# A change to a kernel

A Trainium2 kernel in raw Bass. Each change is traced through the code before it is run; then its result is given, and at the end why.

## The inputs

From the reference program:

~~~python
kernel_name = 'mk_adj_preln_d4_adj_r2_a4d994'
~~~

The reference program's inputs, by name, type and shape:

~~~text
x: float32 [16, 512, 128]
adj: float32 [512, 512]
L0_gnn_alpha_train: float32 [512]
L0_gnn_w: float32 [128, 128]
L0_gnn_d: float32 [128]
L0_gnn_fc_in_w: float32 [128, 128]
L0_gnn_fc_in_b: float32 [128]
L1_gnn_W: float32 [128, 128]
L1_gnn_b_lin: float32 [128]
L1_gnn_b: float32 [128]
L2_gnn_W1: float32 [256, 128]
L2_gnn_b1: float32 [256]
L2_gnn_g1: float32 [256]
L2_gnn_be1: float32 [256]
L2_gnn_W2: float32 [128, 256]
L2_gnn_b2: float32 [128]
L2_gnn_g2: float32 [128]
L2_gnn_be2: float32 [128]
L3_gnn_Wg0: float32 [128, 128]
L3_gnn_bg0: float32 [128]
L3_gnn_Wg1: float32 [128, 128]
L3_gnn_bg1: float32 [128]
L3_gnn_Wih: float32 [4, 512, 128]
L3_gnn_Whh: float32 [4, 512, 128]
L3_gnn_bih: float32 [4, 512]
L3_gnn_bhh: float32 [4, 512]
~~~

## The kernel

This version passes the check below. Parts that the changes do not touch are left out, as marked.

~~~python
from contextlib import ExitStack
from math import comb
import concourse.bass as bass
from concourse import mybir
from concourse.alu_op_type import AluOpType as ALU
ACT = mybir.ActivationFunctionType
AX = mybir.AxisListType
F32 = mybir.dt.float32
F32R = mybir.dt.float32r
P = 128
STEPS = 8
DT = 1.0 / STEPS
# ... lines 13 to 15 left out
SPLIT = 3
PAIR = 2
class Split:
    def __init__(self, hi, lo):
        self.hi, self.lo = hi, lo
    def __getitem__(self, key):
        return Split(self.hi[key], self.lo[key])
    def view(self, pattern, **sizes):
        return Split(self.hi.rearrange(pattern, **sizes), self.lo.rearrange(pattern, **sizes))
def as_f32(ap):
    return ap.bitcast(F32)
def split_matmul(pe, out, w, x, start, stop, shared=False):
    pe.matmul(out, w.hi, x.hi, start=start, stop=False, skip_group_check=shared)
    pe.matmul(out, w.hi, x.lo, start=False, stop=False, skip_group_check=shared)
    return pe.matmul(out, w.lo, x.hi, start=False, stop=stop, skip_group_check=shared)
def wait_some(eng, sem, value):
    if not isinstance(value, int) or value > 0:
        eng.wait_ge(sem, value)
def apart(eng, passed):
    eng.sem_inc(passed)
def build(nc, x, adj, alpha, w, d, fc_w, fc_b, l1_w, l1_blin, l1_b, w1, b1, g1, be1, w2, b2, g2, be2,
          wg0, bg0, wg1, bg1, wih, whh, bih, bhh, out):
    B, N, D = x.shape
    KT = N // P
    PAIRS = B // PAIR
    HID = w1.shape[0] // P
# ... lines 42 to 44 left out
    x_rows = x.rearrange("b (k p) d -> b p k d", p=P)
    out_rows = out.rearrange("b (k p) d -> b p k d", p=P)
    top = ExitStack()
    with top:
        def sb(ctx, name, shape, dt=F32):
            return ctx.enter_context(nc.sbuf_tensor(name, shape, dt))[:]
        def sb_split(ctx, name, shape):
            return Split(sb(ctx, name + "_hi", shape, F32R), sb(ctx, name + "_lo", shape, F32R))
        def sem(name):
            return top.enter_context(nc.semaphore(name))
        bank_a = [top.enter_context(nc.psum_tensor(f"bank_a{i}", [P, 512], F32))[:] for i in range(4)]
        bank_b = [top.enter_context(nc.psum_tensor(f"bank_b{i}", [P, 512], F32))[:] for i in range(4)]
# ... lines 57 to 88 stand in the diff
            last = dve.bn_stats(self.stats[:, t, :], self.tile(X, pair, k, b))
# ... lines 90 to 129 stand in the diff
        x0_hi, x0_lo = sem("x0_hi"), sem("x0_lo")
        def round_x0(act, i):
            act.wait_ge(ln0.has_rows, i + 1)
            act.activation(x0.hi[:, :, :, :], rows[:, :, :, :], ACT.Relu).then_inc(x0_hi, 1)
        def rest_of_x0(dve, i):
            dve.wait_ge(x0_hi, i + 1)
            flat = "p k b d -> p (k b d)"
            dve.scalar_tensor_tensor(x0.lo[:, :, :, :].rearrange(flat), rows[:, :, :, :].rearrange(flat), 0.0,
                                     as_f32(x0.hi[:, :, :, :]).rearrange(flat), ALU.max, ALU.subtract).then_inc(x0_lo, 1)
        with ExitStack() as tmp:
# ... lines 140 to 156 left out
            ones_f = sb(tmp, "ones_f", [P, P])
# ... lines 158 to 187 left out
            def _(pool):
                pool.memset(pow_half[:, :], -0.5)
                pool.memset(ident[:, :], 0.0).then_inc(has_ident, 1)
                pool.wait_ge(has_ident, 1)
                pool.affine_select(out=ident[:, :], in_=ident[:, :], compare_op=ALU.not_equal, fill=1.0,
                                   base=0, pattern=[[-1, P]], channel_multiplier=1).then_inc(has_ident, 1)
                ln0.scales(pool, pow_half, 0)
# ... lines 195 to 262 left out
            def _(dve):
                done = [0]
                def link(ins):
                    done[0] += 1
                    ins.then_inc(link_s, 1)
                    dve.wait_ge(link_s, done[0])
# ... lines 269 to 321 left out
                for f in range(KT, 3 * KT):
# ... lines 323 to 350 left out
                    if f == 2 * KT + 1:
                        dve.wait_ge(r_hi, 1)
                        dve.tensor_tensor(R.lo[:, :, :], r_sum[:, :, :], as_f32(R.hi[:, :, :]), ALU.subtract)
# ... lines 354 to 368 stand in the diff
        h_rows = hn_t.view("p b (k d) -> p b k d", k=KT)
        ln1 = Norm(sb, ctx, sem, passed, "ln1", rows, KT)
        a_filled, a_hi, a_drained = sem("a_filled"), sem("a_hi"), sem("a_drained")
        b_filled, b_hi, b_drained, b_full = sem("b_filled"), sem("b_hi"), sem("b_drained"), sem("b_full")
        has_xb, has_neg, has_mask, has_probs = sem("has_xb"), sem("has_neg"), sem("has_mask"), sem("has_probs")
        has_inv, o_filled, o_drained = sem("has_inv"), sem("out_filled"), sem("out_drained")
        A, A_BANKS, A_SPLITS = 18, 3, 10
        C, C_BANKS, C_SPLITS = 24, 4, 14
        banks_0, banks_1, bank_out = bank_a[:3], [bank_a[3]] + bank_b[:3], bank_b[3]
# ... lines 378 to 386 stand in the diff
                def c_slot(j, f):
                    pe.wait_ge(b_drained, C * j + f + 1)
                    return banks_1[f % C_BANKS]
                def transpose_tiles(bank, tiles):
                    for k, tile in enumerate(tiles):
                        last = pe.transpose(bank[:, k * P:(k + 1) * P], tile, ident[:, :])
                    return last
# ... lines 394 to 449 left out
                def attend(j, b):
                    bank = c_slot(j, OUT[b])
# ... lines 452 to 455 left out
                def out_transposes(j, b):
                    pe.wait_ge(b_drained, C * j + OUT[b] + C_BANKS + 1)
                    pe.wait_ge(o_drained, PAIR * j + b + 1)
# ... lines 459 to 469 stand in the diff
                        project(j)
                    if zero:
# ... lines 472 to 475 left out
                        g_transposes(i, 2)
                    if one:
# ... lines 478 to 485 stand in the diff
                        score(j, 1)
                        attend(j, 0)
                    if zero:
                        g_term(i, 0)
# ... lines 490 to 495 stand in the diff
                        attend(j, 1)
# ... lines 497 to 502 left out
            def _(act):
# ... lines 504 to 515 left out
                def project(j):
                    for b in range(PAIR):
                        act.wait_ge(b_filled, C * j + 2 + b + 1)
                        bank = banks_1[2 + b]
                        act.activation(h_full[:, b, :], bank[:, :], ACT.Identity, bias=blin_col[:, 0:1]).then_inc(b_full, 1)
                        act.activation(h_t.hi[:, b, :], bank[:, :], ACT.Identity, bias=blin_col[:, 0:1]).then_inc(b_hi, 1)
                def exponentials(j, b):
                    for nt in range(KT):
                        act.wait_ge(has_neg, 2 * KT * j + KT * b + nt + 1)
                        act.activation(probs[:, nt, :], scores[:, nt, :], ACT.Exp, bias=neg_max[:, b, nt:nt + 1], scale=-1.0,
                                       accum_out=row_sum[:, b, nt:nt + 1]).then_inc(has_probs, 1)
# ... lines 527 to 534 stand in the diff
                    if one:
# ... lines 536 to 541 stand in the diff
                    if one:
# ... lines 543 to 547 left out
                    if one:
                        project(j)
                        for b in range(PAIR):
# ... lines 551 to 556 stand in the diff
                        ln0.normalise(act, X, i + 1, i + 1)
                        act.wait_ge(a_filled, A * i + 6)
                        round_x0(act, i + 1)
                    if one:
# ... lines 561 to 569 stand in the diff
                turn(PAIRS - 1, True, True, False)
                turn(PAIRS, False, True, False)
            @block.gpsimd
            def _(pool):
                def add_b(j):
                    pool.wait_ge(ln1.has_rows, j + 1)
                    for b in range(PAIR):
# ... lines 577 to 593 stand in the diff
                    dve.wait_ge(a_hi, A_SPLITS * i + f + 1)
                    q, b = power_of(f)
                    bank = banks_0[f % A_BANKS]
                    if q == 0:
                        ins = dve.scalar_tensor_tensor(x_t.lo[:, q, b, :], bank[:, :], 0.0, as_f32(x_t.hi[:, q, b, :]),
# ... lines 599 to 659 left out
                def attention_rows(j, b):
# ... lines 661 to 664 left out
                    for nt in range(KT):
                        xs = X[:, nt, bass.ds(PAIR * j + b, 1), :].rearrange("p a d -> p (a d)")
# ... lines 667 to 677 stand in the diff
                    if one:
# ... lines 679 to 693 left out
                    if zero:
# ... lines 695 to 706 stand in the diff
                        softmax(j, 1)
# ... lines 708 to 712 left out
                    if one:
                        attention_rows(j, 0)
# ... lines 715 to 723 stand in the diff
                    dve.engine_nop().then_inc(b_drained, 1)
                dve.engine_nop().then_inc(o_drained, 1)
                dve.wait_ge(x_in, 16 * (B - PAIR))
                turn(0, True, False, True)
                with dve.Fori(1, PAIRS - 1) as i:
# ... lines 729 to 746 stand in the diff
        mv = sb(ctx, "mv", [P, 3, 2])
# ... lines 748 to 852 stand in the diff
            has_mv, has_bvar, has_brstd, has_bn, bn_link = sem("bn_mv"), sem("bn_var_s"), sem("bn_rstd_s"), sem("bn_done"), sem("bn_link")
            Y = PAIR * HID
            def columns(dve, turn, first, mvs, stats, scale_shift, gamma, beta, n):
# ... lines 856 to 866 left out
            with nc.Block() as block:
                @block.tensor
                def _(pe):
# ... lines 870 to 891 left out
                    product(PAIRS - 1)
# ... lines 893 to 900 stand in the diff
                        for b in range(PAIR):
                            act.wait_ge(agg_filled, PAIR * i + b + 1)
                            act.activation(agg_t.hi[:, b, :], bank_a[PAIR * s + b][:, :], ACT.Copy).then_inc(agg_hi, 1)
# ... lines 904 to 916 left out
                    for s in range(2):
# ... lines 918 to 925 stand in the diff
                def _(dve):
                    def split_f(i, s):
                        dve.wait_ge(f_hi, i + 1)
# ... lines 929 to 934 stand in the diff
                            dve.tensor_tensor(agg_t.lo[:, b, :], bank_a[PAIR * s + b][:, :], as_f32(agg_t.hi[:, b, :]),
                                              ALU.subtract).then_inc(agg_drained, 1)
# ... lines 937 to 954 stand in the diff
                    for i in range(PAIRS - 4, PAIRS):
                        turn(i, i % 2, i + 2 < PAIRS, i + 3 < PAIRS)
                    dve.wait_ge(y_stats, Y * PAIRS)
                    columns(dve, 1, 0, mv[:, 0:HID, :], [stats1[:, a, :, :].rearrange("p b s -> p (b s)") for a in range(HID)],
                            bn1, g1_col[:, :], be1_col[:, :], HID)
# ... lines 960 to 966 stand in the diff
            def hidden(j, a):
                return Y1[:, a, bass.ds(j, 1), :].rearrange("p a n -> p (a n)")
            with nc.Block() as block:
                @block.tensor
                def _(pe):
                    def product(j, s):
                        pe.wait_ge(z_lo_0, j + 1)
# ... lines 974 to 980 stand in the diff
                    with pe.Fori(1, B // RING) as t:
                        for s in range(RING):
                            product(RING * t + s, s)
                @block.scalar
                def _(act):
# ... lines 986 to 1004 left out
                def _(pool):
                    with pool.Fori(0, B // RING) as t:
# ... lines 1007 to 1013 stand in the diff
                def _(dve):
                    def split_z(j, s):
# ... lines 1016 to 1027 stand in the diff
                        dve.bn_stats(stats2[:, bass.ds(j, 1), :].rearrange("p a s -> p (a s)"),
                                     Y2[:, bass.ds(j, 1), :].rearrange("p a n -> p (a n)")).then_inc(y_stats, 1)
# ... lines 1030 to 1043 left out
def phase_c(nc, sb, sb_split, sem, passed, bank_a, bank_b, X, ident, pow_half, at, Y2, bn2,
# ... lines 1045 to 1048 left out
    UNITS = [(1, 0, 0, 1), (1, 0, 1, 2)] + [(p, t, 0, PAIR) for p in range(2, SKIP + 1) for t in range(p)]
    gates_of = lambda t: (INPUT, CELL, OUTPUT) if t == 0 else (INPUT, CELL, FORGET, OUTPUT)
    before = [sum(len(gates_of(u[1])) for u in UNITS[:n]) for n in range(len(UNITS) + 1)]
# ... lines 1052 to 1079 left out
                def _(sp):
                    with nc.allow_non_contiguous_dma(reason="parameter columns"):
                        sp.dma_start(raw[:, 0:SKIP, :, :], wih.rearrange("l (g p) h -> p l g h", p=P)).then_inc(params_in, 16)
                        sp.dma_start(raw[:, SKIP:2 * SKIP - 1, :, :],
                                     whh[1:SKIP].rearrange("l (g p) h -> p l g h", p=P)).then_inc(params_in, 16)
                        sp.dma_start(wg_raw[:, 0, :], wg0).then_inc(params_in, 16)
                        sp.dma_start(wg_raw[:, 1, :], wg1).then_inc(params_in, 16)
                        sp.dma_start(bg_raw[:, 0, :], bg0.partition_broadcast(P)).then_inc(params_in, 16)
                        sp.dma_start(bg_raw[:, 1, :], bg1.partition_broadcast(P)).then_inc(params_in, 16)
                        for l in range(SKIP):
                            sp.dma_start(bih_col[:, l, :], bih[l].rearrange("(g p) -> p g", p=P)).then_inc(params_in, 16)
                            sp.dma_start(bhh_col[:, l, :], bhh[l].rearrange("(g p) -> p g", p=P)).then_inc(params_in, 16)
# ... lines 1092 to 1144 left out
                self.rows = sb(ctx, n + "rows", [P, PAIR, KT, D])
# ... lines 1146 to 1157 left out
                self.hi = sem(n + "hi")
                self.drained = sem(n + "drained")
                self.f_hi = sem(n + "f_hi")
                self.f_lo = sem(n + "f_lo")
# ... lines 1162 to 1166 left out
                self.kept = sem(n + "kept")
# ... lines 1168 to 1178 left out
        def columns(unit, q=None):
# ... lines 1180 to 1254 left out
                def turn(u, ahead):
                    if ahead:
                        for s in streams:
                            s.ln.scales(pool, pow_half, u + 1)
                    for s, n in ORDER:
                        if n in later:
                            lstm_product(s, u, n)
# ... lines 1262 to 1469 left out
            def _(sp):
                with sp.Fori(0, GROUPS) as u:
                    for s in streams:
                        for b in range(PAIR):
                            sp.wait_ge(s.x_done, PAIR * u + b + 2)
                            at_b = PAIR * (STREAMS * u + s.number) + b
                            sp.dma_start(out_rows[bass.ds(at_b, 1)].rearrange("a p k d -> p k (a d)"),
                                         X[:, :, bass.ds(at_b, 1), :].rearrange("p k a d -> p k (a d)")).then_inc(s.stored, 16)
                for s in streams:
                    sp.wait_ge(s.stored, 16 * PAIR * GROUPS)
# ... lines 1480 to 1502 left out
~~~

## The check

Each version is built for the chip and then run in the instruction-level simulator with its race detector on. The run must end, and the outputs must be finite and agree with the reference within bounds. A version can fail by a data race, a semaphore race, a deadlock, NaN or inf, wrong values, a read of memory that it has not written, or a refusal by the build. The simulator fills memory that was never written with NaN and refuses most reads of bytes that still belong to an earlier tile.

## Change 1, to the kernel above

~~~diff
--- before.py
+++ after.py
@@ -57,32 +57,45 @@
         X = sb(top, "X", [P, KT, B, D])
         ident = sb(top, "ident", [P, P])
         pow_half = sb(top, "pow_half", [P, 8])
+        bn2 = sb(top, "bn2", [P, 2])
         passed = sem("passed")
-        adj_rows = sb(top, "adj_rows", [P, KT, N])
-        phase_a(nc, sb, sb_split, sem, passed, bank_a, bank_b, X, ident, pow_half, adj_rows, x_rows, adj,
-                alpha, w, d, fc_w, fc_b, l1_w, l1_blin, l1_b, B, N, D, KT, PAIRS)
         at = sb_split(top, "at", [P, KT, N])
         Y2 = sb(top, "Y2", [P, B, N])
-        bn2 = sb(top, "bn2", [P, 2])
-        phase_b(nc, sb, sb_split, sem, passed, bank_a, bank_b, X, ident, pow_half, adj_rows, at, Y2, bn2,
-                w1, b1, g1, be1, w2, b2, g2, be2, B, N, D, KT, PAIRS, HID)
+        with ExitStack() as middle:
+            ah_t = sb_split(middle, "ah_t", [P, KT, N])
+            m1 = sb_split(middle, "m1", [P, KT, N])
+            layer2 = dict(w1_t=m1[:, 2, 0:2 * P], w2_t=m1[:, 3, 0:2 * D].view("p (a d) -> p a d", a=2), agg_t=m1[:, 0:PAIR, :],
+                          b1_col=sb(middle, "b1_col", [P, HID]), g1_col=sb(middle, "g1_col", [P, HID]),
+                          be1_col=sb(middle, "be1_col", [P, HID]), out_cols=sb(middle, "out_cols", [P, 3]))
+            ln2 = Norm(sb, middle, sem, passed, "ln2", None, KT, PAIRS)
+            phase_a(nc, sb, sb_split, sem, passed, bank_a, bank_b, X, ident, pow_half, [None, m1, ah_t, at], Y2, ln2, layer2,
+                    x_rows, adj, alpha, w, d, fc_w, fc_b, l1_w, l1_blin, l1_b, w1, b1, g1, be1, w2, b2, g2, be2,
+                    B, N, D, KT, PAIRS, HID)
+            phase_b(nc, sb, sb_split, sem, passed, bank_a, bank_b, X, pow_half, ah_t, Y2, bn2, ln2, layer2,
+                    B, N, D, KT, PAIRS, HID)
         phase_c(nc, sb, sb_split, sem, passed, bank_a, bank_b, X, ident, pow_half, at, Y2, bn2,
                 wg0, bg0, wg1, bg1, wih, whh, bih, bhh, out_rows, B, N, D, KT, PAIRS, SKIP, GATES)
 class Norm:
-    def __init__(self, sb, ctx, sem, passed, name, rows, KT):
+    def __init__(self, sb, ctx, sem, passed, name, rows, KT, kept=1):
         self.passed = passed
-        self.stats = sb(ctx, name + "_stats", [P, PAIR * KT, 6])
-        self.mv = sb(ctx, name + "_mv", [P, PAIR * KT, 2])
-        self.var = sb(ctx, name + "_var", [P, PAIR * KT])
-        self.neg_mean = sb(ctx, name + "_neg_mean", [P, PAIR * KT])
-        self.rstd = sb(ctx, name + "_rstd", [P, PAIR * KT])
-        self.shift = sb(ctx, name + "_shift", [P, PAIR * KT])
+        self.kept = kept
+        self.width = PAIR * KT
+        self.stats = sb(ctx, name + "_stats", [P, self.width, 6])
+        self.mv = sb(ctx, name + "_mv", [P, self.width, 2])
+        self.var = sb(ctx, name + "_var", [P, self.width])
+        self.neg_mean = sb(ctx, name + "_neg_mean", [P, self.width])
+        self.rstd = sb(ctx, name + "_rstd", [P, kept * self.width])
+        self.shift = sb(ctx, name + "_shift", [P, kept * self.width])
         self.rows = rows
         self.tiles = [(k, b) for k in range(KT) for b in range(PAIR)]
         self.has_stats, self.has_mv, self.has_var = sem(name + "_has_stats"), sem(name + "_has_mv"), sem(name + "_has_var")
         self.has_rstd, self.has_shift, self.has_rows = sem(name + "_has_rstd"), sem(name + "_has_shift"), sem(name + "_has_rows")
     def tile(self, X, pair, k, b):
         return X[:, k, bass.ds(pair * PAIR + b, 1), :].rearrange("p a d -> p (a d)")
+    def of_turn(self, part, n):
+        return part[:, :] if self.kept == 1 else part[:, bass.ds(n * self.width, self.width)]
+    def of_tile(self, part, n, t):
+        return part[:, t:t + 1] if self.kept == 1 else part[:, bass.ds(n * self.width + t, 1)]
     def statistics(self, dve, X, pair, n):
         apart(dve, self.passed)
         for t, (k, b) in enumerate(self.tiles):
@@ -90,40 +103,49 @@
         last.then_inc(self.has_stats, 1)
         dve.wait_ge(self.has_stats, n + 1)
         apart(dve, self.passed)
-        for t in range(len(self.tiles)):
+        for t in range(self.width):
             last = dve.bn_aggr(self.mv[:, t, :], self.stats[:, t, :])
         last.then_inc(self.has_mv, 1)
         dve.wait_ge(self.has_mv, n + 1)
         dve.tensor_scalar(self.neg_mean[:, :], self.mv[:, :, 0], -1.0, None, ALU.mult)
         dve.tensor_scalar(self.var[:, :], self.mv[:, :, 1], LN_EPS, None, ALU.add).then_inc(self.has_var, 1)
     def scales(self, pool, pow_half, n):
+        rstd = self.of_turn(self.rstd, n)
         pool.wait_ge(self.has_var, n + 1)
-        pool.tensor_tensor(self.rstd[:, :], self.var[:, :], pow_half[:, :], ALU.pow).then_inc(self.has_rstd, 1)
+        pool.tensor_tensor(rstd, self.var[:, :], pow_half[:, :], ALU.pow).then_inc(self.has_rstd, 1)
         pool.wait_ge(self.has_rstd, n + 1)
-        pool.tensor_tensor(self.shift[:, :], self.neg_mean[:, :], self.rstd[:, :], ALU.mult).then_inc(self.has_shift, 1)
+        pool.tensor_tensor(self.of_turn(self.shift, n), self.neg_mean[:, :], rstd, ALU.mult).then_inc(self.has_shift, 1)
     def normalise(self, act, X, pair, n):
         act.wait_ge(self.has_shift, n + 1)
         for t, (k, b) in enumerate(self.tiles):
             last = act.activation(self.rows[:, k, b, :], self.tile(X, pair, k, b), ACT.Identity,
-                                  bias=self.shift[:, t:t + 1], scale=self.rstd[:, t:t + 1])
+                                  bias=self.of_tile(self.shift, n, t), scale=self.of_tile(self.rstd, n, t))
         last.then_inc(self.has_rows, 1)
-    def normalise_dve(self, dve, X, pair, n):
+    def normalise_dve(self, dve, X, pair, n, rows=None):
+        rows = self.rows if rows is None else rows
         dve.wait_ge(self.has_shift, n + 1)
         for t, (k, b) in enumerate(self.tiles):
-            last = dve.tensor_scalar(self.rows[:, k, b, :], self.tile(X, pair, k, b),
-                                     self.rstd[:, t:t + 1], self.shift[:, t:t + 1], ALU.mult, ALU.add)
+            last = dve.tensor_scalar(rows[:, k, b, :], self.tile(X, pair, k, b),
+                                     self.of_tile(self.rstd, n, t), self.of_tile(self.shift, n, t), ALU.mult, ALU.add)
         last.then_inc(self.has_rows, 1)
-def phase_a(nc, sb, sb_split, sem, passed, bank_a, bank_b, X, ident, pow_half, adj_rows, x_rows, adj,
-            alpha, w, d, fc_w, fc_b, l1_w, l1_blin, l1_b, B, N, D, KT, PAIRS):
+def phase_a(nc, sb, sb_split, sem, passed, bank_a, bank_b, X, ident, pow_half, m_t, scratch, ln2, layer2,
+            x_rows, adj, alpha, w, d, fc_w, fc_b, l1_w, l1_blin, l1_b, w1, b1, g1, be1, w2, b2, g2, be2,
+            B, N, D, KT, PAIRS, HID):
     ctx = ExitStack()
     with ctx:
-        m_t = [None] + [sb_split(ctx, f"m{i}_t", [P, KT, N]) for i in (1, 2, 3)]
+        m1, ah_t, at = m_t[1:]
+        w1_t, w2_t = layer2["w1_t"], layer2["w2_t"]
+        adj_rows = sb(ctx, "adj_rows", [P, KT, N])
+        scores = scratch[:, 0:KT, :]
+        probs = scratch[:, KT:2 * KT, :]
+        g_full = scratch[:, 8:8 + PAIR, :]
+        rows = scratch[:, 10:12, :].rearrange("p a n -> p (a n)").rearrange("p (k b d) -> p k b d", k=KT, b=PAIR)
+        g_bias = scratch[:, 12:12 + SPLIT, :]
+        out_t = scratch[:, 15, :]
         R = sb_split(ctx, "R", [P, STEPS + 1, D])
-        g_bias = sb(ctx, "g_bias", [P, SPLIT, N])
         w_l1 = sb_split(ctx, "w_l1", [P, D])
         blin_col = sb(ctx, "blin_col", [P, 1])
         b_row = sb(ctx, "b_row", [P, D])
-        rows = sb(ctx, "rows", [P, KT, PAIR, D])
         x0 = sb_split(ctx, "x0", [P, KT, PAIR, D])
         ln0 = Norm(sb, ctx, sem, passed, "ln0", rows, KT)
         x_in, x_first_in, adj_in, small_in = sem("x_in"), sem("x_first_in"), sem("adj_in"), sem("small_in")
@@ -354,15 +376,25 @@
                     if f == 2 * KT + 2:
                         rest_of_x0(dve, 0)
         x_t = sb_split(ctx, "x_t", [P, SPLIT, PAIR, N])
-        g_full = sb(ctx, "g_full", [P, PAIR, N])
         g_rows = sb_split(ctx, "g_rows", [P, PAIR, KT, D])
         hn_t = sb_split(ctx, "hn_t", [P, PAIR, N])
         h_t = sb_split(ctx, "h_t", [P, PAIR, N])
-        scores = sb(ctx, "scores", [P, KT, N])
         h_full = scores
-        probs = sb(ctx, "probs", [P, KT, N])
         probs_t = sb_split(ctx, "probs_t", [P, KT, N])
-        out_t = sb(ctx, "out_t", [P, N])
+        w1_raw = sb(ctx, "w1_raw", [P, HID, D])
+        w2_raw = sb(ctx, "w2_raw", [P, HID * P])
+        diag = sb(ctx, "diag", [P, KT])
+        deg = sb(ctx, "deg", [P, KT])
+        rows_sum = sb(ctx, "rows_sum", [P, KT])
+        cols_sum = sb(ctx, "cols_sum", [P, KT])
+        dinv = sb(ctx, "dinv", [P, KT])
+        diag_dinv = g_bias[:, 0, :].rearrange("p (k n) -> p k n", k=KT)
+        ones_f = g_bias[:, 1, 0:P]
+        dinv_row = g_bias[:, 2, :]
+        l2_params_in = sem("l2_params_in")
+        l_filled, l_hi, l_drained = sem("l2s_filled"), sem("l2s_hi"), sem("l2s_drained")
+        l_scaled, l_lo, l_ones = sem("l2s_scaled"), sem("l2s_lo"), sem("l2s_ones")
+        has_deg, has_dinv, has_diag_dinv, has_dinv_row, link_l2 = sem("has_deg"), sem("has_dinv"), sem("has_diag_dinv"), sem("has_dinv_row"), sem("l2_link")
         neg_max = sb(ctx, "neg_max", [P, PAIR, KT])
         row_sum = sb(ctx, "row_sum", [P, PAIR, KT])
         inv_sum = sb(ctx, "inv_sum", [P, PAIR, KT])
@@ -378,9 +410,37 @@
         SCORES, PROBS, OUT = (6, 14), (10, 19), (18, 23)
         def power_of(f):
             return (0, f) if f < 2 else ((f - 2) % 2 + 1, (f - 2) // 2)
+        W_FILL, DINV_FILL, SCALED = 4, 5, 6
         with nc.Block() as block:
+            @block.sync
+            def _(sp):
+                with nc.allow_non_contiguous_dma(reason="parameter columns"):
+                    sp.dma_start(w1_raw[:, :, :], w1.rearrange("(a p) d -> p a d", p=P)).then_inc(l2_params_in, 16)
+                    sp.dma_start(w2_raw[:, :], w2).then_inc(l2_params_in, 16)
+                    for name, src in (("b1_col", b1), ("g1_col", g1), ("be1_col", be1)):
+                        sp.dma_start(layer2[name][:, :], src.rearrange("(a p) -> p a", p=P)).then_inc(l2_params_in, 16)
+                    for n, src in enumerate((b2, g2, be2)):
+                        sp.dma_start(layer2["out_cols"][:, n:n + 1], src.rearrange("(p a) -> p a", a=1)).then_inc(l2_params_in, 16)
             @block.tensor
             def _(pe):
+                def adj_transposes(fills):
+                    for f in fills:
+                        if f >= A_BANKS:
+                            pe.wait_ge(l_drained, f - A_BANKS + 1)
+                        transpose_tiles(banks_0[f % A_BANKS],
+                                        [adj_rows[:, nt, (f % SCALED) * P:(f % SCALED + 1) * P] for nt in range(KT)]).then_inc(l_filled, 1)
+                def weight_transposes():
+                    pe.wait_ge(l2_params_in, 8 * 16)
+                    pe.wait_ge(l_drained, W_FILL - A_BANKS + 1)
+                    transpose_tiles(banks_0[W_FILL % A_BANKS], [w1_raw[:, a, :] for a in range(HID)]
+                                    + [w2_raw[:, a * P:(a + 1) * P] for a in range(HID)]).then_inc(l_filled, 1)
+                def dinv_by_column():
+                    pe.wait_ge(has_diag_dinv, 1)
+                    pe.wait_ge(l_drained, DINV_FILL - A_BANKS + 1)
+                    for k in range(KT):
+                        last = pe.matmul(banks_0[DINV_FILL % A_BANKS][:, k * P:(k + 1) * P], ones_f, diag_dinv[:, k, :],
+                                         start=True, stop=True)
+                    last.then_inc(l_filled, 1)
                 def a_slot(i, f):
                     pe.wait_ge(a_drained, A * i + f + 1)
                     return banks_0[f % A_BANKS]
@@ -459,11 +519,17 @@
                     transpose_tiles(bank_out, [out_t[:, k * P:(k + 1) * P] for k in range(KT)]).then_inc(o_filled, 1)
                 def turn(i, zero, one):
                     j = i - 1
+                    final = not zero
                     if zero:
                         x0_transposes(i)
                         m_powers(i, 0)
+                    if final:
+                        pe.wait_ge(a_drained, A * i + A_BANKS)
+                        adj_transposes(range(0, A_BANKS))
                     if one:
                         in_transposes(j)
+                    if final:
+                        adj_transposes(range(A_BANKS, KT))
                     if zero:
                         m_powers(i, 1)
                     if one:
@@ -478,8 +544,13 @@
                         score(j, 0)
                     if zero:
                         g_term(i, 1)
+                    if final:
+                        weight_transposes()
+                        dinv_by_column()
                     if one:
                         probs_transposes(j, 0)
+                    if final:
+                        adj_transposes(range(SCALED, SCALED + 2))
                     if zero:
                         g_transposes(i, 1)
                     if one:
@@ -490,6 +561,8 @@
                     if one:
                         out_transposes(j, 0)
                         probs_transposes(j, 1)
+                    if final:
+                        adj_transposes(range(SCALED + 2, SCALED + KT))
                     if zero:
                         g_transposes(i, 0)
                     if one:
@@ -527,8 +600,26 @@
                 def round_probs(j, b):
                     for kt in range(KT):
                         c_round(j, PROBS[b] + kt, probs_t.hi[:, kt, :])
+                def adj_round(fills):
+                    for f in fills:
+                        act.wait_ge(l_filled, f + 1)
+                        act.activation(at.hi[:, f, :], banks_0[f % A_BANKS][:, :], ACT.Copy).then_inc(l_hi, 1)
+                def weights_round():
+                    act.wait_ge(l_filled, W_FILL + 1)
+                    bank = banks_0[W_FILL % A_BANKS]
+                    act.activation(w1_t.hi, bank[:, 0:HID * P], ACT.Copy)
+                    act.activation(w2_t.hi.rearrange("p a d -> p (a d)"), bank[:, HID * P:2 * HID * P], ACT.Copy).then_inc(l_hi, 1)
+                    act.wait_ge(l_filled, DINV_FILL + 1)
+                    act.activation(dinv_row, banks_0[DINV_FILL % A_BANKS][:, :], ACT.Copy).then_inc(has_dinv_row, 1)
+                def scaled_round(ks):
+                    for k in ks:
+                        act.wait_ge(l_scaled, k + 1)
+                        act.activation(ah_t.hi[:, k, :], g_full[:, k % 2, :], ACT.Copy, scale=dinv[:, k:k + 1]).then_inc(l_hi, 1)
                 def turn(i, zero, one, ahead):
                     j = i - 1
+                    final = not zero
+                    if final:
+                        adj_round(range(0, A_BANKS))
                     if zero:
                         power_round(i, 0)
                         power_round(i, 1)
@@ -536,6 +627,8 @@
                         if zero:
                             act.wait_ge(x0_lo, i + 1)
                         ln1.normalise(act, X, j, j)
+                    if final:
+                        adj_round(range(A_BANKS, KT))
                     if zero:
                         power_round(i, 2)
                         power_round(i, 3)
@@ -551,6 +644,8 @@
                             c_round(j, 4 + b, hn_t.hi[:, b, :])
                     if zero:
                         g_round(i, 2)
+                    if final:
+                        weights_round()
                     if one:
                         exponentials(j, 0)
                     if ahead:
@@ -561,9 +656,13 @@
                         round_probs(j, 0)
                     if zero:
                         g_round(i, 1)
+                    if final:
+                        scaled_round(range(0, 2))
                     if one:
                         exponentials(j, 1)
                         round_probs(j, 1)
+                    if final:
+                        scaled_round(range(2, KT))
                 turn(0, True, False, True)
                 with act.Fori(1, PAIRS - 1) as i:
                     turn(i, True, True, True)
@@ -577,17 +676,22 @@
                         xs = X[:, :, bass.ds(PAIR * j + b, 1), :].rearrange("p k a d -> p k (a d)")
                         last = pool.tensor_tensor(xs, xs, b_row[:, :].unsqueeze(1).to_broadcast([P, KT, D]), ALU.add)
                     last.then_inc(has_xb, 1)
-                def turn(i, one, ahead):
+                def turn(i, one, ahead, final=False):
                     if one:
                         ln1.scales(pool, pow_half, i - 1)
                         add_b(i - 1)
+                    if final:
+                        pool.wait_ge(has_deg, 1)
+                        pool.tensor_tensor(dinv[:, :], deg[:, :], pow_half[:, 0:KT], ALU.pow).then_inc(has_dinv, 1)
                     if ahead:
                         ln0.scales(pool, pow_half, i + 1)
+                    if one:
+                        ln2.scales(pool, pow_half, i - 1)
                 turn(0, False, True)
                 with pool.Fori(1, PAIRS - 1) as i:
                     turn(i, True, True)
                 turn(PAIRS - 1, True, False)
-                turn(PAIRS, True, False)
+                turn(PAIRS, True, False, True)
             @block.vector
             def _(dve):
                 def power_rest(i, f):
@@ -667,11 +771,55 @@
                         last = dve.scalar_tensor_tensor(xs, bank_out[:, nt * D:(nt + 1) * D], inv_sum[:, b, nt:nt + 1],
                                                         xs, ALU.mult, ALU.add)
                     last.then_inc(o_drained, 1)
+                def degrees():
+                    for f in range(KT):
+                        dve.wait_ge(l_hi, f + 1)
+                        dve.tensor_reduce(cols_sum[:, f:f + 1], banks_0[f % A_BANKS][:, :], AX.X, ALU.add)
+                        dve.tensor_tensor(at.lo[:, f, :], banks_0[f % A_BANKS][:, :], as_f32(at.hi[:, f, :]), ALU.subtract).then_inc(l_drained, 1)
+                        if f == A_BANKS - 1:
+                            dve.tensor_reduce(rows_sum[:, :], adj_rows[:, :, :], AX.X, ALU.add)
+                            for k in range(KT):
+                                dve.tensor_tensor_reduce(diag_dinv[:, k, :], adj_rows[:, k, k * P:(k + 1) * P], ident[:, :], 1.0, 0.0,
+                                                         ALU.mult, ALU.add, diag[:, k:k + 1])
+                    dve.wait_ge(l_drained, KT)
+                    dve.scalar_tensor_tensor(deg[:, :], rows_sum[:, :], 1.0, cols_sum[:, :], ALU.add, ALU.add).then_inc(link_l2, 1)
+                    dve.wait_ge(link_l2, 1)
+                    dve.tensor_tensor(deg[:, :], deg[:, :], diag[:, :], ALU.subtract).then_inc(has_deg, 1)
+                def weights_rest():
+                    dve.memset(ones_f, 1.0)
+                    dve.wait_ge(has_dinv, 1)
+                    for k in range(KT):
+                        last = dve.tensor_scalar(diag_dinv[:, k, :], ident[:, :], dinv[:, k:k + 1], None, ALU.mult)
+                    last.then_inc(has_diag_dinv, 1)
+                    dve.wait_ge(l_hi, W_FILL + 1)
+                    bank = banks_0[W_FILL % A_BANKS]
+                    dve.tensor_tensor(w1_t.lo, bank[:, 0:HID * P], as_f32(w1_t.hi), ALU.subtract)
+                    flat = "p a d -> p (a d)"
+                    dve.tensor_tensor(w2_t.lo.rearrange(flat), bank[:, HID * P:2 * HID * P], as_f32(w2_t.hi).rearrange(flat),
+                                      ALU.subtract).then_inc(l_drained, 1)
+                def scaled(ks):
+                    for k in ks:
+                        t = g_full[:, k % 2, :]
+                        if k == 0:
+                            dve.wait_ge(has_dinv_row, 1)
+                            dve.engine_nop().then_inc(l_drained, 1)
+                        dve.wait_ge(l_filled, SCALED + k + 1)
+                        dve.tensor_tensor(t, banks_0[(SCALED + k) % A_BANKS][:, :], dinv_row, ALU.mult).then_inc(l_drained, 1)
+                        dve.wait_ge(l_drained, SCALED + k + 1)
+                        dve.scalar_tensor_tensor(t[:, k * P:(k + 1) * P], ident[:, :], dinv[:, k:k + 1], t[:, k * P:(k + 1) * P],
+                                                 ALU.mult, ALU.add).then_inc(l_scaled, 1)
+                    for k in ks:
+                        dve.wait_ge(l_hi, W_FILL + 1 + k + 1)
+                        dve.scalar_tensor_tensor(ah_t.lo[:, k, :], g_full[:, k % 2, :], dinv[:, k:k + 1], as_f32(ah_t.hi[:, k, :]),
+                                                 ALU.mult, ALU.subtract)
                 def turn(i, zero, one, ahead):
                     j = i - 1
+                    final = not zero
                     if one:
                         dve.wait_ge(a_drained, A * i + A_BANKS)
                         ln1.statistics(dve, X, j, j)
+                    if final:
+                        degrees()
                     if zero:
                         for f in range(4):
                             power_rest(i, f)
@@ -695,12 +843,16 @@
                         g_rest(i, 2)
                     if ahead:
                         ln0.statistics(dve, X, i + 1, i + 1)
+                    if final:
+                        weights_rest()
                     if one:
                         softmax(j, 0)
                     if zero:
                         g_full_of(i, 1)
                     if one:
                         rest_of_probs(j, 0)
+                    if final:
+                        scaled(range(0, 2))
                     if zero:
                         g_rest(i, 1)
                     if one:
@@ -715,9 +867,13 @@
                         rest_of_probs(j, 1)
                     if zero:
                         residual(i)
+                    if final:
+                        scaled(range(2, KT))
                     if one:
                         attention(j, 1)
                         attention_rows(j, 1)
+                        dve.wait_ge(o_drained, PAIR * j + PAIR + 1)
+                        ln2.statistics(dve, X, j, j)
                 for _ in range(A_BANKS):
                     dve.engine_nop().then_inc(a_drained, 1)
                 for _ in range(C_BANKS):
@@ -729,18 +885,13 @@
                     turn(i, True, True, True)
                 turn(PAIRS - 1, True, True, False)
                 turn(PAIRS, False, True, False)
-def phase_b(nc, sb, sb_split, sem, passed, bank_a, bank_b, X, ident, pow_half, adj_rows, at, Y2, bn2,
-            w1, b1, g1, be1, w2, b2, g2, be2, B, N, D, KT, PAIRS, HID):
+def phase_b(nc, sb, sb_split, sem, passed, bank_a, bank_b, X, pow_half, ah_t, Y2, bn2, ln2, layer2,
+            B, N, D, KT, PAIRS, HID):
+    w1_t, w2_t, agg_t = layer2["w1_t"], layer2["w2_t"], layer2["agg_t"]
+    b1_col, g1_col, be1_col, out_cols = layer2["b1_col"], layer2["g1_col"], layer2["be1_col"], layer2["out_cols"]
     ctx = ExitStack()
     with ctx:
         Y1 = sb(ctx, "Y1", [P, HID, B, N])
-        ah_t = sb_split(ctx, "ah_t", [P, KT, N])
-        w1_t = sb_split(ctx, "w1_t", [P, HID * P])
-        w2_t = sb_split(ctx, "w2_t", [P, HID, D])
-        b1_col = sb(ctx, "b1_col", [P, HID])
-        g1_col = sb(ctx, "g1_col", [P, HID])
-        be1_col = sb(ctx, "be1_col", [P, HID])
-        out_cols = sb(ctx, "out_cols", [P, 3])
         bn1 = sb(ctx, "bn1", [P, HID, 2])
         stats1 = sb(ctx, "stats1", [P, HID, B, 6])
         stats2 = sb(ctx, "stats2", [P, B, 6])
@@ -748,105 +899,8 @@
         bn_var = sb(ctx, "bn_var", [P, 4])
         bn_rstd = sb(ctx, "bn_rstd", [P, 4])
         with ExitStack() as tmp:
-            w1_raw = sb(tmp, "w1_raw", [P, HID, D])
-            w2_raw = sb(tmp, "w2_raw", [P, HID * P])
-            loops = sb(tmp, "loops", [P, KT, N])
-            diag = sb(tmp, "diag", [P, KT])
-            junk = sb(tmp, "junk", [P, KT, P])
-            deg = sb(tmp, "deg", [P, KT])
-            rows_sum = sb(tmp, "rows_sum", [P, KT])
-            cols_sum = sb(tmp, "cols_sum", [P, KT])
-            dinv = sb(tmp, "dinv", [P, KT])
-            params_in = sem("l2_params_in")
-            s_filled, s_hi, s_drained = sem("l2s_filled"), sem("l2s_hi"), sem("l2s_drained")
-            has_deg, has_dinv, has_loops, link_s = sem("has_deg"), sem("has_dinv"), sem("has_loops"), sem("l2_link")
-            with nc.Block() as block:
-                @block.sync
-                def _(sp):
-                    with nc.allow_non_contiguous_dma(reason="parameter columns"):
-                        sp.dma_start(w1_raw[:, :, :], w1.rearrange("(a p) d -> p a d", p=P)).then_inc(params_in, 16)
-                        sp.dma_start(w2_raw[:, :], w2).then_inc(params_in, 16)
-                        for dst, src in ((b1_col, b1), (g1_col, g1), (be1_col, be1)):
-                            sp.dma_start(dst[:, :], src.rearrange("(a p) -> p a", p=P)).then_inc(params_in, 16)
-                        for n, src in enumerate((b2, g2, be2)):
-                            sp.dma_start(out_cols[:, n:n + 1], src.rearrange("(p a) -> p a", a=1)).then_inc(params_in, 16)
-                @block.gpsimd
-                def _(pool):
-                    pool.wait_ge(has_deg, 1)
-                    pool.tensor_tensor(dinv[:, :], deg[:, :], pow_half[:, 0:KT], ALU.pow).then_inc(has_dinv, 1)
-                @block.tensor
-                def _(pe):
-                    banks = bank_a + bank_b
-                    for f in range(4):
-                        for nt in range(KT):
-                            last = pe.transpose(banks[f][:, nt * P:(nt + 1) * P], adj_rows[:, nt, f * P:(f + 1) * P], ident[:, :])
-                        last.then_inc(s_filled, 1)
-                    pe.wait_ge(params_in, 8 * 16)
-                    for a in range(HID):
-                        last = pe.transpose(banks[4][:, a * P:(a + 1) * P], w1_raw[:, a, :], ident[:, :])
-                    last.then_inc(s_filled, 1)
-                    for a in range(HID):
-                        last = pe.transpose(banks[5][:, a * P:(a + 1) * P], w2_raw[:, a * P:(a + 1) * P], ident[:, :])
-                    last.then_inc(s_filled, 1)
-                    pe.wait_ge(has_loops, KT)
-                    for f in range(6, 10):
-                        pe.wait_ge(s_drained, max(f - 7, 1))
-                        for nt in range(KT):
-                            last = pe.transpose(banks[f % 8][:, nt * P:(nt + 1) * P],
-                                                loops[:, nt, (f - 6) * P:(f - 5) * P], ident[:, :])
-                        last.then_inc(s_filled, 1)
-                @block.scalar
-                def _(act):
-                    banks = bank_a + bank_b
-                    for f in range(4):
-                        act.wait_ge(s_filled, f + 1)
-                        act.activation(at.hi[:, f, :], banks[f][:, :], ACT.Copy).then_inc(s_hi, 1)
-                    act.wait_ge(s_filled, 5)
-                    act.activation(w1_t.hi[:, :], banks[4][:, 0:HID * P], ACT.Copy).then_inc(s_hi, 1)
-                    act.wait_ge(s_filled, 6)
-                    act.activation(w2_t.hi[:, :, :].rearrange("p a d -> p (a d)"), banks[5][:, 0:HID * P], ACT.Copy).then_inc(s_hi, 1)
-                    for f in range(6, 10):
-                        act.wait_ge(s_filled, f + 1)
-                        act.activation(ah_t.hi[:, f - 6, :], banks[f % 8][:, :], ACT.Copy, scale=dinv[:, f - 6:f - 5]).then_inc(s_hi, 1)
-                @block.vector
-                def _(dve):
-                    banks = bank_a + bank_b
-                    done = [0]
-                    def link(ins):
-                        done[0] += 1
-                        ins.then_inc(link_s, 1)
-                        dve.wait_ge(link_s, done[0])
-                    dve.tensor_reduce(rows_sum[:, :], adj_rows[:, :, :], AX.X, ALU.add)
-                    for k in range(KT):
-                        dve.tensor_tensor_reduce(junk[:, k, :], adj_rows[:, k, k * P:(k + 1) * P], ident[:, :], 1.0, 0.0,
-                                                 ALU.mult, ALU.add, diag[:, k:k + 1])
-                    for f in range(4):
-                        dve.wait_ge(s_hi, f + 1)
-                        dve.tensor_reduce(cols_sum[:, f:f + 1], banks[f][:, :], AX.X, ALU.add)
-                        dve.tensor_tensor(at.lo[:, f, :], banks[f][:, :], as_f32(at.hi[:, f, :]), ALU.subtract).then_inc(s_drained, 1)
-                    dve.wait_ge(s_drained, 4)
-                    link(dve.scalar_tensor_tensor(deg[:, :], rows_sum[:, :], 1.0, cols_sum[:, :], ALU.add, ALU.add))
-                    dve.tensor_tensor(deg[:, :], deg[:, :], diag[:, :], ALU.subtract).then_inc(has_deg, 1)
-                    for f, part, bank in ((4, w1_t, banks[4]), (5, w2_t.view("p a d -> p (a d)"), banks[5])):
-                        dve.wait_ge(s_hi, f + 1)
-                        dve.tensor_tensor(part.lo[:, :], bank[:, 0:HID * P], as_f32(part.hi[:, :]), ALU.subtract).then_inc(s_drained, 1)
-                    link(dve.tensor_copy(loops[:, :, :], adj_rows[:, :, :]))
-                    for k in range(KT):
-                        blk = loops[:, k, k * P:(k + 1) * P]
-                        last = dve.tensor_tensor(blk, blk, ident[:, :], ALU.add)
-                    link(last)
-                    dve.wait_ge(has_dinv, 1)
-                    for k in range(KT):
-                        dve.tensor_scalar(loops[:, k, :], loops[:, k, :], dinv[:, k:k + 1], None, ALU.mult).then_inc(has_loops, 1)
-                    for f in range(6, 10):
-                        dve.wait_ge(s_hi, f + 1)
-                        dve.scalar_tensor_tensor(ah_t.lo[:, f - 6, :], banks[f % 8][:, :], dinv[:, f - 6:f - 5],
-                                                 as_f32(ah_t.hi[:, f - 6, :]), ALU.mult, ALU.subtract).then_inc(s_drained, 1)
-        with ExitStack() as tmp:
             rows = sb(tmp, "rows2", [P, KT, PAIR, D])
             f_in = sb_split(tmp, "f_in", [P, 2, KT, PAIR, D])
-            agg_t = sb_split(tmp, "agg_t", [P, PAIR, N])
-            ln2 = Norm(sb, tmp, sem, passed, "ln2", rows, KT)
             f_hi, f_lo = sem("f2_hi"), sem("f2_lo")
             agg_filled, agg_hi, agg_drained = sem("agg_filled"), sem("agg_hi"), sem("agg_drained")
             y_filled, y_read, y_stats = sem("y_filled"), sem("y_read"), sem("y_stats")
@@ -893,8 +947,6 @@
                 @block.scalar
                 def _(act):
                     def split_f(i, s):
-                        wait_some(act, f_lo, i)
-                        ln2.normalise(act, X, i, i)
                         act.wait_ge(ln2.has_rows, i + 1)
                         act.activation(f_in.hi[:, s, :, :, :], rows[:, :, :, :], ACT.Relu).then_inc(f_hi, 1)
                     def turn(i, s, ahead):
@@ -918,8 +970,6 @@
                         turn(PAIRS - 2 + s, s, False)
                 @block.gpsimd
                 def _(pool):
-                    with pool.Fori(0, PAIRS) as i:
-                        ln2.scales(pool, pow_half, i)
                     pool.wait_ge(has_bvar, 1)
                     pool.tensor_tensor(bn_rstd[:, 0:HID], bn_var[:, 0:HID], pow_half[:, 0:HID], ALU.pow).then_inc(has_brstd, 1)
                 @block.vector
@@ -929,6 +979,9 @@
                         flat = "p k b d -> p (k b d)"
                         dve.scalar_tensor_tensor(f_in.lo[:, s, :, :, :].rearrange(flat), rows[:, :, :, :].rearrange(flat), 0.0,
                                                  as_f32(f_in.hi[:, s, :, :, :]).rearrange(flat), ALU.max, ALU.subtract).then_inc(f_lo, 1)
+                    def normalise(i):
+                        wait_some(dve, f_lo, i)
+                        ln2.normalise_dve(dve, X, i, i, rows)
                     def turn(i, s, ahead, further):
                         for b in range(PAIR):
                             dve.wait_ge(agg_hi, PAIR * i + b + 1)
@@ -937,18 +990,17 @@
                         if ahead:
                             split_f(i + 2, s)
                         if further:
-                            ln2.statistics(dve, X, i + 3, i + 3)
+                            normalise(i + 3)
                         for b in range(PAIR):
                             for a in range(HID):
                                 dve.wait_ge(y_read, Y * i + HID * b + a + 1)
                                 apart(dve, passed)
                                 dve.bn_stats(stats1[:, a, bass.ds(PAIR * i + b, 1), :].rearrange("p a n -> p (a n)"),
                                              Y1[:, a, bass.ds(PAIR * i + b, 1), :].rearrange("p a n -> p (a n)")).then_inc(y_stats, 1)
-                    ln2.statistics(dve, X, 0, 0)
-                    split_f(0, 0)
-                    ln2.statistics(dve, X, 1, 1)
-                    split_f(1, 1)
-                    ln2.statistics(dve, X, 2, 2)
+                    for i in range(2):
+                        normalise(i)
+                        split_f(i, i)
+                    normalise(2)
                     with dve.Fori(0, PAIRS // 2 - 2) as t:
                         for s in range(2):
                             turn(2 * t + s, s, True, True)
@@ -960,7 +1012,8 @@
         with ExitStack() as tmp:
             RING = 4
             AHEAD = 2
-            z = sb_split(tmp, "z", [P, RING, HID, N])
+            z_own = sb_split(tmp, "z", [P, 2, HID, N])
+            z = [z_own[:, 0, :, :], z_own[:, 1, :, :], ah_t[:, 0:HID, :], ah_t[:, HID:2 * HID, :]]
             has_z, z_hi_0, z_hi_1 = sem("has_z"), sem("z_hi_0"), sem("z_hi_1")
             z_lo_0, z_lo_1 = sem("z_lo_0"), sem("z_lo_1")
             o_filled, o_read = sem("o_filled"), sem("o_read")
@@ -974,7 +1027,7 @@
                         pe.wait_ge(z_lo_1, j + 1)
                         wait_some(pe, o_read, j + 1 - RING)
                         for a in range(HID):
-                            last = split_matmul(pe, bank_a[s][:, :], w2_t[:, a, :], z[:, s, a, :], a == 0, a == HID - 1)
+                            last = split_matmul(pe, bank_a[s][:, :], w2_t[:, a, :], z[s][:, a, :], a == 0, a == HID - 1)
                         last.then_inc(o_filled, 1)
                     for s in range(RING):
                         product(s, s)
@@ -1007,7 +1060,7 @@
                         for s in range(RING):
                             j = RING * t + s
                             pool.wait_ge(z_hi_1, j + 1)
-                            pool.tensor_tensor(z.lo[:, s, 1, :], hidden(j, 1), as_f32(z.hi[:, s, 1, :]), ALU.subtract).then_inc(z_lo_1, 1)
+                            pool.tensor_tensor(z[s].lo[:, 1, :], hidden(j, 1), as_f32(z[s].hi[:, 1, :]), ALU.subtract).then_inc(z_lo_1, 1)
                     pool.wait_ge(has_bvar, 2)
                     pool.tensor_tensor(bn_rstd[:, 2:3], bn_var[:, 2:3], pow_half[:, 0:1], ALU.pow).then_inc(has_brstd, 1)
                 @block.vector
@@ -1016,12 +1069,12 @@
                         dve.wait_ge(has_z, HID * j + HID)
                         wait_some(dve, o_filled, j + 1 - RING)
                         for a in reversed(range(HID)):
-                            last = dve.tensor_copy(z.hi[:, s, a, :], hidden(j, a))
+                            last = dve.tensor_copy(z[s].hi[:, a, :], hidden(j, a))
                             if a == 1:
                                 last.then_inc(z_hi_1, 1)
                         last.then_inc(z_hi_0, 1)
                         dve.wait_ge(z_hi_0, j + 1)
-                        dve.tensor_tensor(z.lo[:, s, 0, :], hidden(j, 0), as_f32(z.hi[:, s, 0, :]), ALU.subtract).then_inc(z_lo_0, 1)
+                        dve.tensor_tensor(z[s].lo[:, 0, :], hidden(j, 0), as_f32(z[s].hi[:, 0, :]), ALU.subtract).then_inc(z_lo_0, 1)
                     def product_stats(j):
                         dve.wait_ge(o_read, j + 1)
                         apart(dve, passed)
~~~

### Trace

1. The diff in order.
- Allocation: `Y2`, `at`, `bn2` move ahead of phase A; a `middle` scope holds `ah_t`, `m1`, `layer2`, `ln2`.
- `Norm`: `kept` columns of `rstd`/`shift`, indexed by turn; `normalise_dve` takes `rows`.
- Phase A: `m_t` becomes `[None, m1, ah_t, at]`; `scores`, `probs`, `g_full`, `rows`, `g_bias`, `out_t` become slices of `Y2`; new small tiles, a sync block, semaphores `l_*`.
- PE, ACT, DVE, Pool: the layer-2 setup runs in the `final` turn on `banks_0`; `ln2` statistics and scales run in every turn with `one`.
- Phase B: setup block removed, VectorE normalises, `agg_t` lies in `m1`, half of the `z` ring in `ah_t`.

2. Shapes. D = 128, N = 512, KT = 4, HID = 2 fit the slices. `scratch[:, 15, :]` needs B of at least 16; B = 16 makes PAIRS 8. Slices 0:4, 4:8, 8:10, 10:12, 12:15 and 15 are disjoint. `rows` is 2 x 512 = 4 x 2 x 128. In `m1`, `agg_t` is rows 0 and 1, `w1_t` row 2, `w2_t` the first 256 of row 3, also disjoint.

3. Does phase A fit? In KiB at B = 16: X 32, `ident` 0.5, `at` 16, `Y2` 32, `ah_t` 16, `m1` 16, `adj_rows` 8, R 9, `w_l1` 1, `b_row` 0.5, `x0` 8, `x_t` 24, `g_rows` 8, `hn_t` 8, `h_t` 8, `probs_t` 16, raws 2: 205 KiB = 209920 bytes. Smalls: `pow_half` 32, `bn2` 8, columns 36, `ln2` 832, `blin_col` 4, `ln0` and `ln1` 768, five of 16, three of 32: 1856. Total 211776, against the about 208 KiB the Trainium skill gives as usable after the descriptor scratch. With 32-byte rounding it is about 212000, still inside. The setup's temporaries sit on a base about 22 KiB larger; their sizes are left out. Phase B: 176.5 + 16 + 4 KiB plus about 2.5 of smalls fits.

4. Are the power matrices overwritten while TensorE reads them? `at.hi` is first overwritten by `adj_round`, behind `l_filled` 1. PE issues that transpose after `pe.wait_ge(a_drained, A * i + A_BANKS)`, at i = 8 the value 147, meaning 3 nops and all 144 drains. The skill states that matmuls complete in program order, so all reads of `m_t` are finished. The same edge covers `ah_t` and `m1`.

5. Bank slots, three banks, fills 0 to 9. Fill 3 waits `l_drained` 1, fill 4 waits 2, fill 5 waits 3, fill 6 waits 4, fill 7 waits 5, fill 8 waits 6, fill 9 waits 7. Increments: `degrees` gives 1 to 4, `weights_rest` 5, the nop after `has_dinv_row` 6, `scaled` 7 to 10. The sixth covers fill 5, read only by ACT, and follows ACT's read. For other fills DVE reads after `l_hi`, thus after ACT. No two engines touch one bank together.

6. `l_hi`: four from `adj_round`, one from `weights_round`, then 6 to 9. `scaled` waits `W_FILL + 1 + k + 1`, namely 6 for k = 0 and 9 for k = 3. `t` is `g_full[:, k % 2]`: k = 2 overwrites k = 0's row after 6 was seen, so ACT has read it, and DVE's own low-part read precedes in order. Between the product and the diagonal update, DVE waits `SCALED + k + 1` = 7 for k = 0, which is the product's own increment.

7. `degrees`: could `diag` or `rows_sum` be read early? They are issued after f = 2, before f = 3's increment; `dve.wait_ge(l_drained, KT)` needs that later instruction of the same FIFO engine. `deg` is linked by `link_l2`. Closed.

8. `g_bias` reuse: `ones_f` and `diag_dinv` are written by DVE after the last zero turn; `dinv_row` is written by ACT after `l_filled` 6, which follows `has_diag_dinv`, itself after all DVE reads of `g_bias`. PE reads `ones_f` behind the same increment, since the memset precedes. Four start matmuls clear bits over the bank, but none accumulates, so data stay.

9. Deadlock in the final turn? DVE issues `ln1.statistics`, then `degrees`, whose f = 3 needs ACT past `ln1.normalise` and PE past `in_transposes`; both need only Pool's `ln1.scales` and earlier slots. Pool waits `has_deg` after `add_b`, whose `has_rows` ACT already gave. PE reaches the weights after `score(j, 0)`; DVE issues `has_diag_dinv` before it waits `l_hi` 5, and ACT gives `l_hi` 5 before it waits `l_filled` 6. Then softmax 0, exponentials 0, probs, fills 6 and 7, `scaled` 0 and 1 follow in matching order on all engines. Fills 8 and 9 follow `probs_transposes(j, 1)`, before DVE's second `scaled`. No cycle appears; the inner waits of some helpers are left out.

10. Values. Fill 6 + k holds adj transposed, times `dinv` of the row node across columns, plus `ident` times `dinv` on the diagonal block, then times `dinv[:, k]`. That equals the removed (adj + I) scaling: same matrix, different rounding order.

11. `ln2` each turn with `one`: DVE waits `o_drained` 2j + 3, one nop plus two per pair, so the rows of X have landed. Can `var` be overwritten before Pool reads it? Pool runs `ln2.scales(i - 1)` before `ln1.scales(i)`, and the next turn's attention depends on that through `has_shift`, ACT and PE. Ordered. Kept columns are 8 x 8 = 64 wide, the last 56:64.

12. Phase B. `normalise(i)` waits `f_lo` i, so `rows` is free of ACT's read: `f_lo` follows `f_hi`. The removed ACT wait on `f_lo` is replaced by `has_rows`, which follows DVE's earlier `split_f`. In `turn(i)`, splits through i + 2 give `f_lo` i + 3, what `normalise(i + 3)` needs. `rows2` is written whole before ACT reads it.

13. Parameters: eight DMAs give 128, waited by PE; the block's end separates later readers. The `z` ring in `ah_t` begins in a later block, after the aggregation. `w2_t` in `m1` is not touched by it.

14. Weighing: no fault is found. The riskiest new access is ACT's write of `at.hi` over a power matrix, closed by the `a_drained` wait before `adj_transposes`. What remains is the space margin near 1 KiB and the unprinted setup temporaries. The forecast is a pass.

Verdict before the run: it passes the check (chance of passing: 77 in 100).

### Result

The version passed the check.

## Why change 1 passed

A near version failed with a data race:

~~~text
RaceCondition: Single-core race (core 0)
WRITE(rows2) without proper synchronization with prior op READ(rows2) which is DVE instruction #1210, but this WRITE is only synchronized with DVE instructions through #1209.
Prior Instruction I-3367 : DVE TensorScalarPtr wait:S[f2_hi]>=1 out=[dt.float32r@f_in_lo_set:[[2048, 128], [1, 1024]]] in=[dt.float32@rows2_set:[[1024, 128], [1, 1024]], 0, dt.float32@f_in_hi_set:[[2048, 128], [1, 1024]]] op0=AluOpType.max reverse0=False op1=AluOpType.subtract reverse1=False apply_transpose=False is_tensor_scalar_addr=False is_scalar_tensor_tensor=True is_tensor_tensor_scan=False negate_second_output=False  update:S[f2_lo]++1
[cut]
~~~

From that version to this one:

~~~diff
--- before.py
+++ after.py
@@ -980,4 +980,7 @@
                         dve.scalar_tensor_tensor(f_in.lo[:, s, :, :, :].rearrange(flat), rows[:, :, :, :].rearrange(flat), 0.0,
                                                  as_f32(f_in.hi[:, s, :, :, :]).rearrange(flat), ALU.max, ALU.subtract).then_inc(f_lo, 1)
+                    def normalise(i):
+                        wait_some(dve, f_lo, i)
+                        ln2.normalise_dve(dve, X, i, i, rows)
                     def turn(i, s, ahead, further):
                         for b in range(PAIR):
@@ -988,5 +991,5 @@
                             split_f(i + 2, s)
                         if further:
-                            ln2.normalise_dve(dve, X, i + 3, i + 3, rows)
+                            normalise(i + 3)
                         for b in range(PAIR):
                             for a in range(HID):
@@ -996,7 +999,7 @@
                                              Y1[:, a, bass.ds(PAIR * i + b, 1), :].rearrange("p a n -> p (a n)")).then_inc(y_stats, 1)
                     for i in range(2):
-                        ln2.normalise_dve(dve, X, i, i, rows)
+                        normalise(i)
                         split_f(i, i)
-                    ln2.normalise_dve(dve, X, 2, 2, rows)
+                    normalise(2)
                     with dve.Fori(0, PAIRS // 2 - 2) as t:
                         for s in range(2):
~~~

The place most easily broken is `rows2` in phase B. Change 1 moves its writer from ScalarE to VectorE, which also reads it in `split_f`, so every refill is a write after VectorE's own read.

The guard is `wait_some(dve, f_lo, i)` in `normalise`. `split_f` reads `rows` in its `scalar_tensor_tensor` and ends in `.then_inc(f_lo, 1)`. With i = 1 the wait needs `f_lo` 1, from `split_f(0, 0)`; `normalise(2)` needs 2; in `turn(i)` the splits through i + 2 give i + 3, which `normalise(i + 3)` needs.

The near version calls `ln2.normalise_dve` directly. Its message names a prior READ(rows2), DVE #1210, waiting `S[f2_hi]>=1` and updating `S[f2_lo]`: the read of the first `split_f`. The write is synchronized only through #1209. The writing instruction is cut, but is likely the refill for i = 1. `dve.wait_ge(self.has_shift, n + 1)` does not order it, because nothing before that signal waits on this read.

The rule is the message's: program order on VectorE does not count as ordering between a read and a later overwrite. The Trainium skill's VectorE page measures stale read-after-write without a semaphore, but gives no measurement of write-after-read, so the effect on a chip is not run. Before the change, ScalarE's `wait_some(act, f_lo, i)` held this edge.

The trace in hindsight. Step 12 decided it: it finds `normalise(i)` waiting on `f_lo` i and the count i + 3. Its reason is partial: it credits the wait with freeing `rows` from "ACT's read", while the near run shows VectorE's own read is what it must cover. The last step names `at.hi` as riskiest instead.

Step 5 is false: "For other fills DVE reads after `l_hi`, thus after ACT." For fills 6 to 9 VectorE waits on `l_filled`, and ScalarE reads `g_full`, not the bank.

Step 6 gives too weak a reason in "DVE's own low-part read precedes in order": that is true as program order, but order alone is what the checker rejects. Later `softmax(j, 1)`, `exponentials` and `probs_transposes(j, 1)` before fill 8 likely order it; some lines are left out.

The pass settles the space margin and the helpers' waits in step 9.

To carry over. When a buffer's writer moves onto the engine that also reads it, check that each refill stands behind a wait that covers that engine's own last read, or behind an explicit drain; the checker does not accept VectorE's program order for this.
